# Final feed-forward phase: mix and residual sum divided between the Vector and GpSimd engines, with the normalise order and its waits rearranged

A Trainium2 kernel in raw Bass, reviewed for correctness before it was run.

## The reference

~~~python
import numpy as np
import jax
import jax.numpy as jnp
def _softmax(x, axis=-1):
    return jax.nn.softmax(x, axis=axis)
def _gelu(x):
    return jax.nn.gelu(x, approximate=True)
def _silu(x):
    return jax.nn.silu(x)
def _sigmoid(x):
    return jax.nn.sigmoid(x)
def _layernorm(x, axis=-1, eps=1e-05):
    m = jnp.mean(x, axis=axis, keepdims=True)
    v = jnp.var(x, axis=axis, keepdims=True)
    return (x - m) / jnp.sqrt(v + eps)
def _scatter_add(tgt, idx, src, axis=0):
    return tgt.at[idx].add(src)
def _segment_sum(src, seg, n):
    return jax.ops.segment_sum(src, seg, n)
kernel_name = 'mk_macaron_d1_jaxref_r8_d34b66'
def setup_inputs(seed: int=0):
    np.random.seed(seed)
    _w = jnp.asarray
    def _L0_attn_setup():
        import jax, jax.numpy as jnp
        import numpy as np
        from jax import lax
        H, KVH, D, CHUNK = (32, 8, 128, 128)
        ROPE_THETA = 10000.0
        RMS_EPS = 1e-05
        def _rope_tables(L):
            inv_freq = 1.0 / ROPE_THETA ** (jnp.arange(0, D, 2, dtype=jnp.float32) / D)
            ang = jnp.arange(L, dtype=jnp.float32)[:, None] * inv_freq
            cos = jnp.concatenate([jnp.cos(ang), jnp.cos(ang)], axis=-1)[:, None, :]
            sin = jnp.concatenate([jnp.sin(ang), jnp.sin(ang)], axis=-1)[:, None, :]
            return (cos, sin)
        def _apply_rope(x, cos, sin):
            half = D // 2
            rot = jnp.concatenate([-x[..., half:], x[..., :half]], axis=-1)
            return x * cos + rot * sin
        key = jax.random.key(seed)
        ks = jax.random.split(key, 10)
        B, L, HID = (1, 512, 512)
        s = lambda fan: 1.0 / np.sqrt(fan)
        return {'hidden_states': jax.random.normal(ks[0], (B, L, HID), jnp.float32), 'Wq': jax.random.normal(ks[1], (H * D, HID), jnp.float32) * s(HID), 'Wk': jax.random.normal(ks[2], (KVH * D, HID), jnp.float32) * s(HID), 'Wv': jax.random.normal(ks[3], (KVH * D, HID), jnp.float32) * s(HID), 'Wo': jax.random.normal(ks[4], (HID, H * D), jnp.float32) * s(H * D), 'Wg': jax.random.normal(ks[5], (H * D, HID), jnp.float32) * (s(HID) * 2 ** (-2.5)), 'Win': jax.random.normal(ks[6], (H, HID), jnp.float32) * s(HID), 'dt_bias': jnp.zeros((H,), jnp.float32), 'A_log_bias': jnp.log(jax.random.uniform(ks[7], (H,), jnp.float32, 1.0, 16.0)), 'gnorm_w': jnp.ones((D,), jnp.float32)}
    _L0_attn_in = _L0_attn_setup()
    def _L0_ffn_setup():
        import jax, jax.numpy as jnp
        import numpy as np
        K_TOP = 8
        key = jax.random.key(seed)
        k1, k2, k3 = jax.random.split(key, 3)
        B, S, H, E = (4, 512, 512, 64)
        hidden_states = jax.random.normal(k1, (B, S, H), dtype=jnp.float32)
        router_weight = jax.random.normal(k2, (E, H), dtype=jnp.float32)
        router_bias = jnp.zeros((E,), dtype=jnp.float32)
        expert_bias = jax.random.normal(k3, (E, H), dtype=jnp.float32) * 0.1
        return {'hidden_states': hidden_states, 'router_weight': router_weight, 'router_bias': router_bias, 'expert_bias': expert_bias}
    _L0_ffn_in = _L0_ffn_setup()
    _d = {'L0_attn_hidden_states': _L0_attn_in['hidden_states'], 'L0_attn_Wq': _L0_attn_in['Wq'], 'L0_attn_Wk': _L0_attn_in['Wk'], 'L0_attn_Wv': _L0_attn_in['Wv'], 'L0_attn_Wo': _L0_attn_in['Wo'], 'L0_attn_Wg': _L0_attn_in['Wg'], 'L0_attn_Win': _L0_attn_in['Win'], 'L0_attn_dt_bias': _L0_attn_in['dt_bias'], 'L0_attn_A_log_bias': _L0_attn_in['A_log_bias'], 'L0_attn_gnorm_w': _L0_attn_in['gnorm_w'], 'L0_ffn_router_weight': _L0_ffn_in['router_weight'], 'L0_ffn_router_bias': _L0_ffn_in['router_bias'], 'L0_ffn_expert_bias': _L0_ffn_in['expert_bias']}
    _x0 = _d['L0_attn_hidden_states']
    _d['L0_attn_hidden_states'] = jax.random.normal(jax.random.fold_in(jax.random.key(seed), 1), (1, 2048, 512), dtype=_x0.dtype)
    del _x0
    return _d
def reference(L0_attn_hidden_states, L0_attn_Wq, L0_attn_Wk, L0_attn_Wv, L0_attn_Wo, L0_attn_Wg, L0_attn_Win, L0_attn_dt_bias, L0_attn_A_log_bias, L0_attn_gnorm_w, L0_ffn_router_weight, L0_ffn_router_bias, L0_ffn_expert_bias):
    def _L0_attn_ref(hidden_states, Wq, Wk, Wv, Wo, Wg, Win, dt_bias, A_log_bias, gnorm_w):
        import jax, jax.numpy as jnp
        import numpy as np
        from jax import lax
        H, KVH, D, CHUNK = (32, 8, 128, 128)
        ROPE_THETA = 10000.0
        RMS_EPS = 1e-05
        def _rope_tables(L):
            inv_freq = 1.0 / ROPE_THETA ** (jnp.arange(0, D, 2, dtype=jnp.float32) / D)
            ang = jnp.arange(L, dtype=jnp.float32)[:, None] * inv_freq
            cos = jnp.concatenate([jnp.cos(ang), jnp.cos(ang)], axis=-1)[:, None, :]
            sin = jnp.concatenate([jnp.sin(ang), jnp.sin(ang)], axis=-1)[:, None, :]
            return (cos, sin)
        def _apply_rope(x, cos, sin):
            half = D // 2
            rot = jnp.concatenate([-x[..., half:], x[..., :half]], axis=-1)
            return x * cos + rot * sin
        B, L, HID = hidden_states.shape
        NC = L // CHUNK
        q = (hidden_states @ Wq.T).reshape(B, L, H, D)
        k = (hidden_states @ Wk.T).reshape(B, L, KVH, D)
        v = (hidden_states @ Wv.T).reshape(B, L, KVH, D)
        cos, sin = _rope_tables(L)
        q = _apply_rope(q, cos, sin)
        k = _apply_rope(k, cos, sin)
        k = jnp.repeat(k, H // KVH, axis=2)
        v = jnp.repeat(v, H // KVH, axis=2)
        dt = jax.nn.softplus(hidden_states @ Win.T + dt_bias)
        A = -jnp.exp(A_log_bias)
        g = dt * A
        def chunked(t):
            return t.transpose(0, 2, 1, 3).reshape(B, H, NC, CHUNK, D)
        qc, kc = (chunked(q), chunked(k))
        xc = chunked(v * dt[..., None])
        gc = g.transpose(0, 2, 1).reshape(B, H, NC, CHUNK)
        G = jnp.cumsum(gc, axis=-1)
        scores = jnp.einsum('bhnid,bhnjd->bhnij', qc, kc)
        idx = jnp.arange(CHUNK)
        causal = idx[:, None] >= idx[None, :]
        decay = jnp.where(causal, jnp.exp(G[..., :, None] - G[..., None, :]), 0.0)
        y_intra = jnp.einsum('bhnij,bhnjd->bhnid', scores * decay, xc)
        Glast = G[..., -1:]
        k_dec = kc * jnp.exp(Glast - G)[..., None]
        cstates = jnp.einsum('bhnjd,bhnje->bhnde', k_dec, xc)
        chunk_decay = jnp.exp(G[..., -1])
        def step(state, inp):
            dec, cs = inp
            return (state * dec + cs, state)
        init = jnp.zeros((B, H, D, D), hidden_states.dtype)
        _, prev = lax.scan(step, init, (chunk_decay.transpose(2, 0, 1)[..., None, None], cstates.transpose(2, 0, 1, 3, 4)))
        prev = prev.transpose(1, 2, 0, 3, 4)
        y_inter = jnp.einsum('bhnid,bhnde->bhnie', qc * jnp.exp(G)[..., None], prev)
        y = (y_intra + y_inter).reshape(B, H, L, D).transpose(0, 2, 1, 3)
        rms = jnp.sqrt(jnp.mean(jnp.square(y), axis=-1, keepdims=True) + RMS_EPS)
        y = y / rms * gnorm_w
        gate = (hidden_states @ Wg.T).reshape(B, L, H, D)
        y = y * (gate * jax.nn.sigmoid(gate))
        return y.reshape(B, L, H * D) @ Wo.T
    def _L0_ffn_ref(hidden_states, router_weight, router_bias, expert_bias):
        import jax, jax.numpy as jnp
        import numpy as np
        K_TOP = 8
        B, S, H = hidden_states.shape
        E = router_weight.shape[0]
        T = B * S
        flat = hidden_states.reshape(T, H)
        logits = jnp.einsum('th,eh->te', flat, router_weight) + router_bias
        scores = jax.nn.softmax(logits, axis=-1)
        topk_w, topk_idx = jax.lax.top_k(scores, K_TOP)
        w_sum = topk_w.sum(axis=-1, keepdims=True)
        w_dense = jnp.zeros((T, E), dtype=scores.dtype).at[jnp.arange(T)[:, None], topk_idx].add(topk_w)
        bias_mix = jnp.einsum('te,eh->th', w_dense, expert_bias)
        out = flat * w_sum + bias_mix
        return out.reshape(B, S, H)
    x = L0_attn_hidden_states
    x = x + 0.5 * _L0_ffn_ref(_layernorm(x, axis=-1), L0_ffn_router_weight, L0_ffn_router_bias, L0_ffn_expert_bias)
    x = x + _L0_attn_ref(_layernorm(x, axis=-1), L0_attn_Wq, L0_attn_Wk, L0_attn_Wv, L0_attn_Wo, L0_attn_Wg, L0_attn_Win, L0_attn_dt_bias, L0_attn_A_log_bias, L0_attn_gnorm_w)
    x = x + 0.5 * _L0_ffn_ref(_layernorm(x, axis=-1), L0_ffn_router_weight, L0_ffn_router_bias, L0_ffn_expert_bias)
    return x
_drawn_inputs = setup_inputs
def setup_inputs(seed=0):
    import zlib
    import numpy as np
    out = dict(_drawn_inputs(seed))
    spreads = {'L0_attn_dt_bias': (0.0, 0.8),
     'L0_attn_gnorm_w': (1.0, 0.6),
     'L0_ffn_router_bias': (0.0, 0.8)}
    factors = {'L0_attn_Win': 2.755, 'L0_attn_A_log_bias': 3.496}
    for name, (base, spread) in spreads.items():
        noise = np.random.default_rng([zlib.crc32(name.encode()), seed]).standard_normal(out[name].shape)
        drawn = base * np.exp(spread * noise) if base else spread * noise
        out[name] = jnp.asarray(drawn.astype(out[name].dtype))
    for name, factor in factors.items():
        out[name] = (out[name] * factor).astype(out[name].dtype)
    return out
~~~

## The kernel before

This version passed the check below.

Parts that the change does not touch are left out, as marked.

~~~python
from contextlib import ExitStack
import numpy as np
import concourse.bass as bass
from concourse import mybir
F32 = mybir.dt.float32
BF16 = mybir.dt.bfloat16
ALU = mybir.AluOpType
ACT = mybir.ActivationFunctionType
AX = mybir.AxisListType
P = 128
HID = 512
KT = HID // P
H, KVH = 32, 8
G = H // KVH
L = 2048
NCH = L // P
BLK = 4
TB = BLK * P
NB = L // TB
NE = 64
TOPK = 8
EPS = 1e-5
GW = G * P
NPIECE = 2 + 3 * G
PK, PQ, PV_, PG, PO = 0, 1, 1 + G, 2 + G, 2 + 2 * G
NFILL = 2 + 2 * G
FILLS = {0: {"A": 0, "B": 1, "C": 2}, 1: {"A": 3, "B": 4, "C": 5}, 2: {"A": 6, "B": 7}, 3: {"A": 8, "C": 9}}
EARLY = {10: (0, 1), 11: (3, 4), 12: (6,), 13: (8,)}
MID = {10: (2,), 11: (5,), 12: (7,), 13: (9,)}
N_EARLY = sum(len(i) for i in EARLY.values())
FIRST = len(FILLS[0])
# ... lines 32 to 58 left out
def build(nc, x, cos, sin, masks, wall, rwt, rb, eb2, wint, dtb, alog, gn, out):
    with ExitStack() as ctx:
        def sb(name, shape, dt=F32):
            return ctx.enter_context(nc.sbuf_tensor(name, shape, dt))
        class Sem:
            def __init__(self, name, per=0, before=0, free=0):
                self.sem = ctx.enter_context(nc.semaphore(name))
# ... lines 66 to 69 left out
        ACC = sb("ACC", [P, NCH, HID])
        XTH = sb("XTH", [P, KT, L], BF16)
        XTL = sb("XTL", [P, KT, L], BF16)
        COS = sb("COS", [P, L])
        SIN = sb("SIN", [P, L])
        WH = sb("WH", [P, NPIECE, HID], BF16)
        WL = sb("WL", [P, NPIECE, HID], BF16)
        STAGE = sb("STAGE", [P, 2, HID])
        EG = sb("EG", [P, NCH * H])
        WJ = sb("WJ", [P, NCH * H])
        DT = sb("DT", [P, NCH * H])
        DCH = sb("DCH", [P, NCH * H])
        GH = sb("GH", [P, NCH * H], BF16)
        GL = sb("GL", [P, NCH * H], BF16)
        IDF = sb("IDF", [P, P])
        MB = sb("MB", [P, 3, P], BF16)
        DM = sb("DM", [P, G, P])
        HALF = sb("HALF", [P, G])
        EPSC = sb("EPSC", [P, G])
        GNH = sb("GNH", [P, 1])
        RWT = sb("RWT", [P, KT, NE])
        RB = sb("RB", [P, NE])
        EBH = sb("EBH", [P, HID], BF16)
        EBL = sb("EBL", [P, HID], BF16)
        BS = sb("BS", [P, 2, BLK, 6])
        MV = sb("MV", [P, 2, BLK, 2])
        VE = sb("VE", [P, 2, BLK])
        RSTD = sb("RSTD", [P, 2, BLK])
        NMR = sb("NMR", [P, 2, BLK])
        BANK = [ctx.enter_context(nc.psum_tensor(f"B{i}", [P, 512], F32)) for i in range(8)]
        RING = BANK[0:2]
        B_S, B_D, B_PV, B_IN, B_CS, B_T = BANK[2:8]
        LOGITS, TURNED, MIX, DOTS = BANK[0], BANK[1], BANK[2:6], BANK[6]
        def memory(stack, tensors):
            return [stack.enter_context(nc.sbuf_tensor(name, shape, dt)) for name, shape, dt in tensors]
        with ExitStack() as over:
            MASKS, ONES, DTB, ALOG, SPD, GF = memory(over, (
                ("MASKS", [P, 3, P], F32), ("ONES", [P, P], F32), ("DTB", [P, H], F32), ("ALOG", [P, H], F32),
                ("SPD", [P, 2, 7, BLK * H], F32), ("GF", [P, NCH * H], F32)))
        MH = sb("MH", [P, G, P], BF16)
        ML = sb("ML", [P, G, P], BF16)
        PF = sb("PF", [P, GW])
        PH = sb("PH", [P, 2, GW], BF16)
        PL = sb("PL", [P, 2, GW], BF16)
        WVF = sb("WVF", [P, G, P])
        WVH = sb("WVH", [P, GW], BF16)
        WVL = sb("WVL", [P, GW], BF16)
        YF = sb("YF", [P, GW])
        SQ = sb("SQ", [P, G, P])
        SS = sb("SS", [P, G])
        RM = sb("RM", [P, G])
        RR = sb("RR", [P, G])
        ZTH = sb("ZTH", [P, GW], BF16)
        ZTL = sb("ZTL", [P, GW], BF16)
        ST = sb("ST", [P, GW])
        STH = sb("STH", [P, GW], BF16)
        STL = sb("STL", [P, GW], BF16)
# ... lines 127 to 136 left out
        QS = sb("QS", [P, 2, TB])
        QF = sb("QF", [P, 2, TB])
        QH = sb("QH", [P, 2, G, TB], BF16)
        QL = sb("QL", [P, 2, G, TB], BF16)
        KH = sb("KH", [P, 2, TB], BF16)
        KL = sb("KL", [P, 2, TB], BF16)
        KDH = sb("KDH", [P, 2, TB], BF16)
        KDL = sb("KDL", [P, 2, TB], BF16)
        VF = sb("VF", [P, 2, TB])
        VH = sb("VH", [P, 2, TB], BF16)
        VL = sb("VL", [P, 2, TB], BF16)
        G2 = sb("G2", [P, BLK + 1, GW])
        KF = sb("KF", [P, TB])
        TH = sb("TH", [P, GW])
        LTF, TRIF = MASKS[:, 0, :], MASKS[:, 1, :]
        LTB, TRIB, IDB = MB[:, 0, :], MB[:, 1, :], MB[:, 2, :]
# ... lines 153 to 196 left out
        f_mv, f_ve, f_rstd, f_nmr = ([Sem(f"{n}{w}", 1) for w in range(2)] for n in ("f_mv", "f_ve", "f_rstd", "f_nmr"))
        f_bs, f_xn = ([Sem(f"{n}{w}", 4) for w in range(2)] for n in ("f_bs", "f_xn"))
        f_tp, f_xnt, f_lg, f_mx, f_mr, f_nm, f_ex = (Sem(n, k) for n, k in (
            ("f_tp", 4), ("f_xnt", 4), ("f_lg", 1), ("f_mx", 1), ("f_mr", 1), ("f_nm", 1), ("f_ex", 1)))
        f_gate, f_l = Sem("f_gate", 9), Sem("f_l", 1)
        f_wt, f_wtc, f_mix, f_ax, f_acc = (Sem(n, k) for n, k in (
            ("f_wt", 1), ("f_wtc", 1), ("f_mix", 4), ("f_ax", 4), ("f_acc", 4)))
        f_tp2, f_xth, f_xtl = (Sem(n, 4) for n in ("f_tp2", "f_xth", "f_xtl"))
        d_dot, d_x, d_abs, d_e, d_e2, d_g, d_gh, d_gl, d_cum, d_exp, d_wj = (Sem(n, 1) for n in (
# ... lines 206 to 225 left out
        def v_use(b):
            return ring_order(False)[("F", b - 1, PV_)] if b else PV_ - NFILL - FIRST
        def gate_use(b):
            return ring_order(False)[("F", b - 1, NFILL - 1)] if b else -1 - FIRST
        def k_use(b):
            return turn_order(False)[("K", b - 1)] if b else -1
        @block.sync
        def _(sp):
# ... lines 234 to 242 left out
            def load_weights(g):
                for i in range(NPIECE):
                    if 2 <= i < PO + 2:
                        signal, k = wl_of(i - 2)
                        sp.wait_ge(signal.sem, signal.at(g, k))
                    else:
                        sp.wait_ge(wol_ready.sem, wol_ready.at(g, (i - 2 - PO) if i > PO else i - 2))
                    sp.dma_start(STAGE[:, i % 2, :], wall[g, i] if isinstance(g, int)
                                 else wall[bass.ds(g, 1), i].rearrange("a p n -> (a p) n")).then_inc(w_landed[i % 2].sem, 16)
            load_weights(0)
            with sp.Fori(1, KVH) as g:
                load_weights(g)
            for k in range(NB):
                sp.wait_ge(f_acc.sem, f_acc.at(NB + k, 3))
                sp.dma_start(out[k], ACC[:, k * BLK:(k + 1) * BLK, :]).then_inc(out_sent.sem, 16)
            sp.wait_ge(out_sent.sem, 16 * NB)
        def chunks_of(f):
            return ACC[:, f % NB * BLK:(f % NB + 1) * BLK, :]
        def dve_stats(dve, w, f, chunks=range(BLK)):
            if w == 0 and f < NB:
                dve.wait_ge(x_landed[f].sem, 16)
            if w == 1:
                dve.wait_ge(f_acc.sem, f_acc.at(f, 3))
            if f:
                dve.wait_ge(f_nmr[w].sem, f_nmr[w].at(f - 1, 0))
            A = chunks_of(f)
# ... lines 269 to 272 left out
            dve.wait_ge(f_bs[w].sem, f_bs[w].at(f, BLK - 1))
            for i in range(BLK):
                ins = nc.vector.bn_aggr(MV[:, w, i, :], BS[:, w, i, :])
            ins.then_inc(f_mv[w].sem, 1)
        def pool_rstd(pool, w, f):
            pool.wait_ge(f_mv[w].sem, f_mv[w].at(f, 0))
            if f:
                pool.wait_ge(f_xn[w].sem, f_xn[w].at(f - 1, 3))
            nc.gpsimd.tensor_tensor(VE[:, w, :], MV[:, w, :, 1], EPSC[:, :], ALU.add)
            nc.gpsimd.tensor_scalar(NMR[:, w, :], MV[:, w, :, 0], -1.0, None, ALU.mult).then_inc(f_ve[w].sem, 1)
            pool.wait_ge(f_ve[w].sem, f_ve[w].at(f, 0))
            nc.gpsimd.tensor_tensor(RSTD[:, w, :], VE[:, w, :], HALF[:, 0:BLK], ALU.pow).then_inc(f_rstd[w].sem, 1)
            pool.wait_ge(f_rstd[w].sem, f_rstd[w].at(f, 0))
            nc.gpsimd.tensor_tensor(NMR[:, w, :], NMR[:, w, :], RSTD[:, w, :], ALU.mult).then_inc(f_nmr[w].sem, 1)
        def act_normalise(act, w, f):
            act.wait_ge(f_nmr[w].sem, f_nmr[w].at(f, 0))
            if w == 1:
                act.wait_ge(f_ax.sem, f_ax.at(f, 3))
            elif 2 <= f < NB + 2:
                act.wait_ge(f_tp2.sem, f_tp2.at(min(f - 2, NB - 1), 3))
            elif f >= NB + 2:
                act.wait_ge(f_ax.sem, f_ax.at(f - 2, 3))
            A = chunks_of(f)
            for i in range(BLK):
                nc.scalar.activation(XN[:, f % 2, i, :], A[:, i, :], ACT.Identity, bias=NMR[:, w, i:i + 1],
                                     scale=RSTD[:, w, i:i + 1]).then_inc(f_xn[w].sem, 1)
        def pe_turn(pe, f):
            for i in range(BLK):
                pe.wait_ge(f_xn[0].sem, f_xn[0].at(f, i))
                if 2 <= f < NB:
                    pe.wait_ge(f_xtl.sem, f_xtl.at(f - 2, i))
                elif f >= NB + 2:
                    pe.wait_ge(f_acc.sem, f_acc.at(f - 2, i))
                elif f % NB:
                    pe.wait_ge(f_xnt.sem, f_xnt.at(f - 1, i))
                for k in range(KT):
                    ins = nc.tensor.transpose(MIX[i][:, k * P:(k + 1) * P], XN[:, f % 2, i, k * P:(k + 1) * P], IDF[:, :])
                ins.then_inc(f_tp.sem, 1)
        def act_turned(act, f):
            for i in range(BLK):
                act.wait_ge(f_tp.sem, f_tp.at(f, i))
                nc.scalar.activation(XNT[:, i, :], MIX[i][:, :], ACT.Copy).then_inc(f_xnt.sem, 1)
        def pe_logits(pe, f):
            if f:
                pe.wait_ge(f_l.sem, f_l.at(f - 1, 0))
            for i in range(BLK):
                pe.wait_ge(f_xnt.sem, f_xnt.at(f, i))
                for k in range(KT):
                    ins = nc.tensor.matmul(LOGITS[:, i * NE:(i + 1) * NE], XNT[:, i, k * P:(k + 1) * P], RWT[:, k, :],
                                           start=(k == 0), stop=(k == KT - 1))
            ins.then_inc(f_lg.sem, 1)
        def dve_gate(dve, f):
            dve.wait_ge(f_lg.sem, f_lg.at(f, 0))
            nc.vector.tensor_tensor(LG[:, :, :], LOGITS[:, 0:BLK * NE].rearrange("p (b e) -> p b e", b=BLK),
                                    RB[:, None, :].broadcast_to([P, BLK, NE]), ALU.add).then_inc(f_l.sem, 1)
            dve.wait_ge(f_l.sem, f_l.at(f, 0))
            for i in range(BLK):
# ... lines 330 to 339 left out
            dve.wait_ge(f_ex.sem, f_ex.at(f, 0))
            nc.vector.tensor_reduce(SUM[:, :], EX[:, :, :], AX.X, ALU.add).then_inc(f_gate.sem, 1)
            nc.vector.tensor_tensor(WU[:, :, :], MK[:, :, :], EX[:, :, :], ALU.mult).then_inc(f_gate.sem, 1)
            dve.wait_ge(f_gate.sem, f_gate.at(f, 1))
            nc.vector.reciprocal(RC[:, :], SUM[:, :]).then_inc(f_gate.sem, 1)
            dve.wait_ge(f_gate.sem, f_gate.at(f, 2))
            nc.vector.tensor_reduce(S8[:, :], WU[:, :, :], AX.X, ALU.add).then_inc(f_gate.sem, 1)
            dve.wait_ge(f_gate.sem, f_gate.at(f, 3))
            nc.vector.tensor_scalar(HRC[:, :], RC[:, :], 0.5, None, ALU.mult).then_inc(f_gate.sem, 1)
            dve.wait_ge(f_gate.sem, f_gate.at(f, 5))
            nc.vector.tensor_tensor(WN[:, :, :], WU[:, :, :], HRC[:, :, None].broadcast_to([P, BLK, NE]), ALU.mult).then_inc(f_gate.sem, 1)
            nc.vector.tensor_tensor(WS[:, :], S8[:, :], HRC[:, :], ALU.mult)
            dve.wait_ge(f_gate.sem, f_gate.at(f, 6))
            nc.vector.tensor_copy(WHL[:, :, 0:NE], WN[:, :, :]).then_inc(f_gate.sem, 1)
# ... lines 354 to 361 left out
        def pe_weights(pe, f):
            pe.wait_ge(f_gate.sem, f_gate.at(f, 8))
            WTP = TURNED[:, 0:256].bitcast(BF16)
# ... lines 365 to 369 left out
            nc.scalar.activation(WT[:, :, :], TURNED[:, 0:256].bitcast(BF16).rearrange("p (b t) -> p b t", b=BLK),
                                 ACT.Copy).then_inc(f_wtc.sem, 1)
        def pe_mix(pe, f):
            pe.wait_ge(f_wtc.sem, f_wtc.at(f, 0))
            for i in range(BLK):
                if (f + 1) % NB:
                    pe.wait_ge(f_xnt.sem, f_xnt.at(f + 1, i))
                nc.tensor.matmul(MIX[i][:, :], WT[:, i, :], EBH[:, :], start=True, stop=False)
                nc.tensor.matmul(MIX[i][:, :], WT[:, i, :], EBL[:, :], start=False, stop=True).then_inc(f_mix.sem, 1)
        def dve_scaled(dve, f):
            A = chunks_of(f)
            dve.wait_ge(f_xn[0].sem, f_xn[0].at(f, 3))
            for i in range(BLK):
                nc.vector.scalar_tensor_tensor(A[:, i, :], XN[:, f % 2, i, :], WS[:, i:i + 1], A[:, i, :],
                                               ALU.mult, ALU.add).then_inc(f_ax.sem, 1)
        def dve_add(dve, f):
            A = chunks_of(f)
            for i in range(BLK):
                dve.wait_ge(f_ax.sem, f_ax.at(f, i))
                dve.wait_ge(f_mix.sem, f_mix.at(f, i))
                nc.vector.tensor_tensor(A[:, i, :], A[:, i, :], MIX[i][:, :], ALU.add).then_inc(f_acc.sem, 1)
        def pe_turn2(pe, f):
            for i in range(BLK):
                pe.wait_ge(f_xn[1].sem, f_xn[1].at(f, i))
                pe.wait_ge(f_acc.sem, f_acc.at(f, i))
                for k in range(KT):
                    ins = nc.tensor.transpose(MIX[i][:, k * P:(k + 1) * P], XN[:, f % 2, i, k * P:(k + 1) * P], IDF[:, :])
                ins.then_inc(f_tp2.sem, 1)
        def pe_dt(pe, f):
            for i in range(BLK):
                pe.wait_ge(f_xtl.sem, f_xtl.at(f, i))
                tok = f * TB + i * P
                for k in range(KT):
                    ins = mm3(DOTS[:, (f * BLK + i) * H:(f * BLK + i + 1) * H],
                              XTH[:, k, tok:tok + P], XTL[:, k, tok:tok + P], WINH[:, k, :], WINL[:, k, :],
                              k == 0, k == KT - 1)
            ins.then_inc(d_dot.sem, 1)
        def act_turned2(act, f):
            for i in range(BLK):
                act.wait_ge(f_tp2.sem, f_tp2.at(f, i))
                nc.scalar.activation(XTH[:, :, f * TB + i * P:f * TB + (i + 1) * P],
                                     MIX[i][:, :].rearrange("p (k t) -> p k t", k=KT), ACT.Copy).then_inc(f_xth.sem, 1)
        def dve_turned2(dve, f):
            for i in range(BLK):
                dve.wait_ge(f_xth.sem, f_xth.at(f, i))
                tok = f * TB + i * P
                nc.vector.tensor_tensor(XTL[:, :, tok:tok + P], MIX[i][:, :].rearrange("p (k t) -> p k t", k=KT),
                                        XTH[:, :, tok:tok + P], ALU.subtract).then_inc(f_xtl.sem, 1)
        BH = BLK * H
# ... lines 419 to 423 left out
        def dve_dt_in(dve, f):
            dve.wait_ge(d_dot.sem, d_dot.at(f, 0))
            nc.vector.tensor_tensor(rows(SPX[:, f % 2]), rows(DOTS[:, f * BH:(f + 1) * BH]), by_head(DTB), ALU.add).then_inc(d_x.sem, 1)
            dve.wait_ge(d_x.sem, d_x.at(f, 0))
            nc.vector.scalar_tensor_tensor(SPA[:, f % 2], SPX[:, f % 2], -1.0, SPX[:, f % 2], ALU.mult, ALU.max).then_inc(d_abs.sem, 1)
# ... lines 429 to 431 left out
        def dve_dt(dve, f):
            dve.wait_ge(d_e.sem, d_e.at(f, 0))
            nc.vector.tensor_scalar(SP2[:, f % 2], SPE[:, f % 2], 2.0, None, ALU.add).then_inc(d_e2.sem, 1)
            dve.wait_ge(d_e2.sem, d_e2.at(f, 0))
            nc.vector.reciprocal(SPR[:, f % 2], SP2[:, f % 2]).then_inc(d_series.sem, 1)
# ... lines 437 to 445 left out
            for i, d in enumerate((15, 13, 11, 9, 7, 5, 3)):
                dve.wait_ge(d_series.sem, d_series.at(f, 3 + i))
                nc.vector.scalar_tensor_tensor(p, p, 1.0 / d, y, ALU.add, ALU.mult).then_inc(d_series.sem, 1)
            dve.wait_ge(d_series.sem, d_series.at(f, 10))
            nc.vector.scalar_tensor_tensor(p, p, 1.0, s, ALU.add, ALU.mult).then_inc(d_series.sem, 1)
            dve.wait_ge(d_series.sem, d_series.at(f, 11))
            nc.vector.scalar_tensor_tensor(DT[:, cols], p, 2.0, x_, ALU.mult, ALU.add).then_inc(d_series.sem, 1)
            dve.wait_ge(d_series.sem, d_series.at(f, 12))
            dve.wait_ge(a_ready.sem, 1)
            nc.vector.scalar_tensor_tensor(rows(GF[:, cols]), rows(DT[:, cols]), -1.0, by_head(ALOG), ALU.mult, ALU.mult).then_inc(d_g.sem, 1)
        def pool_dt(pool, f):
            cols = slice(f * BH, (f + 1) * BH)
            pool.wait_ge(d_g.sem, d_g.at(f, 0))
            nc.gpsimd.tensor_copy(GH[:, cols], GF[:, cols]).then_inc(d_gh.sem, 1)
            pool.wait_ge(d_gh.sem, d_gh.at(f, 0))
            nc.gpsimd.tensor_tensor(GL[:, cols], GF[:, cols], GH[:, cols], ALU.subtract).then_inc(d_gl.sem, 1)
        def pe_sums(pe, f):
            pe.wait_ge(d_g.sem, d_g.at(f, 0))
# ... lines 464 to 473 left out
        def pool_wj(pool, f):
            cols = slice(f * BH, (f + 1) * BH)
            pool.wait_ge(d_exp.sem, d_exp.at(f, 0))
            nc.gpsimd.tensor_tensor(WJ[:, cols], WJ[:, cols], DT[:, cols], ALU.mult).then_inc(d_wj.sem, 1)
        @block.tensor
        def _(pe):
# ... lines 480 to 642 left out
        def _(act):
# ... lines 644 to 656 left out
            def last_use(g, i):
                order = ring_order(False)
                act.wait_ge(ring_full.sem, ring_full.at(g, order[("F", NB - 2, i if i <= PV_ else NFILL - 1)]))
            def swap(g, b, j, use):
                sl = (j + 1) % 2
                act.wait_ge(ring_full.sem, ring_full.at(g, use))
                act.wait_ge(qf_ready.sem, qf_ready.at(g, 5 * b + j - (2 if j else 1)))
                nc.scalar.activation(QS[0:64, sl, :], bank(use)[64:128, :], ACT.Copy)
                nc.scalar.activation(QS[64:128, sl, :], bank(use)[0:64, :], ACT.Copy).then_inc(swap_ready.sem, 1)
# ... lines 666 to 720 left out
            for k in range(NB):
# ... lines 722 to 732 left out
                split_hi(0, 3 * k)
                act_normalise(act, 1, k)
                act_turned2(act, k)
                if k + 2 < NB:
                    act_normalise(act, 0, k + 2)
            act_dt_exp(act, NB - 1)
            for item in range(NFILL):
# ... lines 740 to 754 left out
            def step(g, n, last, first=False):
                b, s = divmod(n, BLK)
                ring = ring_order(last)
                def slot(x, part):
                    if x not in filled(n, last):
                        return
                    item = filled(n, last)[x]
                    use = item - FIRST if first else ring[("F", b, item)]
                    if item < PV_:
                        (swap(g, b + 1, item, use) if part == 0 else hi(g, b + 1, item))
                    elif part == 0 and item == PV_:
                        values(g, b + 1, use)
                    elif part == 0:
                        gate(g, b + 1, item - PG, use, use - 1)
                def next_weights(when):
                    for i in () if last else when.get(n, ()):
                        last_use(g, i)
                        split_hi(g + 1, i)
# ... lines 773 to 800 left out
                    for i in range(PO + 2, NPIECE):
                        split_hi(g, i)
                if filled(n, last).get("B", 0) >= PG:
                    slot("B", 0)
                slot("A", 1)
                slot("C", 0)
                slot("B", 1)
                if s == 1 and filled(n, last):
                    keys_hi(g, b + 1)
            step(0, 0, False, True)
            with act.Fori(0, KVH - 1) as g:
                for n in steps(False):
                    step(g, n, False)
            for n in steps(True):
                step(KVH - 1, n, True)
            act_normalise(act, 0, NB)
            zt_hi(KVH - 1, NCH - 1, ring_order(True)[("W", NCH - 2)])
            act_turned(act, NB)
            act_normalise(act, 0, NB + 1)
            for f in range(NB, 2 * NB):
                act_exp(act, f)
                if f + 1 < 2 * NB:
                    act_turned(act, f + 1)
                act_weights(act, f)
                if f + 2 < 2 * NB:
                    act_normalise(act, 0, f + 2)
        @block.gpsimd
        def _(pool):
            for signal in (pl_ready, ql_ready, wvf_ready, wvl_ready, rm_ready):
                pool.sem_inc(signal.sem, signal.free)
            nc.gpsimd.memset(HALF[:, :], -0.5).then_inc(const_pool.sem, 1)
            nc.gpsimd.memset(EPSC[:, :], EPS).then_inc(const_pool.sem, 1)
            pool.wait_ge(const_pool.sem, 2)
            def split_lo(g, i):
                pool.wait_ge(wh_ready.sem, wh_ready.at(g, i))
                nc.gpsimd.tensor_tensor(WL[:, i, :], STAGE[:, i % 2, :], WH[:, i, :], ALU.subtract).then_inc(wl_of(i)[0].sem, 1)
            def times_sin(g, b, j):
                sl = (j + 1) % 2
                pool.wait_ge(swap_ready.sem, swap_ready.at(g, 5 * b + j))
                t0 = b % NB * TB
                nc.gpsimd.tensor_tensor(QS[:, sl, :], QS[:, sl, :], SIN[:, t0:t0 + TB], ALU.mult).then_inc(sin_ready.sem, 1)
            def lo(g, b, j):
                pool.wait_ge(qh_ready.sem, qh_ready.at(g, 5 * b + j))
                if j:
                    ins = nc.gpsimd.tensor_tensor(QL[:, b % 2, j - 1, :], QF[:, (j - 1) % 2, :], QH[:, b % 2, j - 1, :], ALU.subtract)
                else:
                    ins = nc.gpsimd.tensor_tensor(KL[:, b % 2, :], KF[:, :], KH[:, b % 2, :], ALU.subtract)
                ins.then_inc(ql_ready.sem, 1)
            def tab(T, g, n):
                at = n % NCH * H + n // NCH * G
                return T[:, at + g * G:at + (g + 1) * G] if isinstance(g, int) else T[:, bass.ds(g * G + at, G)]
            def masked_g(g, n):
                pool.wait_ge(logdecay_full.sem, logdecay_full.at(g, n - 1))
                tri = TRIB[:, None, :].broadcast_to([P, G, P])
                nc.gpsimd.tensor_tensor(MH[:, :, :], tri, tab(GH, g, n)[:, :, None].broadcast_to([P, G, P]), ALU.mult)
                nc.gpsimd.tensor_tensor(ML[:, :, :], tri, tab(GL, g, n)[:, :, None].broadcast_to([P, G, P]), ALU.mult).then_inc(m_ready.sem, 1)
            def masked_dt(g, n):
                pool.wait_ge(p_ready.sem, p_ready.at(g, n - 1))
                nc.gpsimd.tensor_tensor(DM[:, :, :], TRIB[:, None, :].broadcast_to([P, G, P]),
                                        tab(DT, g, n)[:, :, None].broadcast_to([P, G, P]), ALU.mult).then_inc(dm_ready.sem, 1)
            def weighted_v(g, n):
# ... lines 862 to 866 left out
                if s == 0:
                    pool.wait_ge(v_ready.sem, v_ready.at(g, b))
                nc.gpsimd.tensor_tensor(WVF[:, :, :], VF[:, b % 2, None, s * P:(s + 1) * P].broadcast_to([P, G, P]),
                                            tab(WJ, g, n)[:, :, None].broadcast_to([P, G, P]), ALU.mult).then_inc(wvf_ready.sem, 1)
            def wv_lo(g, n):
# ... lines 872 to 874 left out
                pool.wait_ge(cs_full.sem, cs_full.at(g, cs_event(n - 1)))
                nc.gpsimd.tensor_tensor(WVL[:, :], WVF[:, :, :].rearrange("p h e -> p (h e)"), WVH[:, :], ALU.subtract).then_inc(wvl_ready.sem, 1)
            def p_lo(g, n):
                pool.wait_ge(ph_ready.sem, ph_ready.at(g, n))
                nc.gpsimd.tensor_tensor(PL[:, n % 2, :], PF[:, :], PH[:, n % 2, :], ALU.subtract).then_inc(pl_ready.sem, 1)
            def inv_rms(g, n):
                pool.wait_ge(ss_ready.sem, ss_ready.at(g, n))
                nc.gpsimd.tensor_tensor(RM[:, :], SS[:, :], EPSC[:, :], ALU.add).then_inc(rm_ready.sem, 1)
                pool.wait_ge(rm_ready.sem, rm_ready.at(g, n))
                pool.wait_ge(z_ready.sem, z_ready.at(g, n - 1))
                nc.gpsimd.tensor_tensor(RR[:, :], RM[:, :], HALF[:, :], ALU.pow).then_inc(rr_ready.sem, 1)
            pool_rstd(pool, 0, 0)
            pool_rstd(pool, 0, 1)
            for k in range(NB):
                if k >= 2:
                    pool_wj(pool, k - 2)
                for i in range(max(3 * k - 2, 0), 3 * k + 1):
                    split_lo(0, i)
                pool_rstd(pool, 1, k)
                if k + 2 < NB:
                    pool_rstd(pool, 0, k + 2)
                if k:
                    pool_dt(pool, k - 1)
# ... lines 898 to 914 left out
            def step(g, n, last):
# ... lines 916 to 928 left out
                sine("A")
                if not filled(n, last):
                    inv_rms(g, n)
                if nxt and filled(n, last):
                    wv_lo(g, n + 1)
                if not (last and n >= NCH - 2):
                    masked_dt(g, n + 2)
                if nxt and not filled(n, last):
                    wv_lo(g, n + 1)
                sine("B")
                if filled(n, last):
                    inv_rms(g, n)
                for i in () if last else MID.get(n, ()):
                    split_lo(g + 1, i)
                sine("C")
            step(0, 0, False)
            with pool.Fori(0, KVH - 1) as g:
                for n in steps(False):
                    step(g, n, False)
            for n in steps(True):
                step(KVH - 1, n, True)
            for f in range(NB, 2 * NB):
                pool_rstd(pool, 0, f)
        @block.vector
        def _(dve):
            for signal in (ql2_ready, s_ready, p_ready, qf_ready, ring_free, turn_free, z_ready, wol_ready, inter_read, y_ready, ss_ready,
                           st_ready, stl_ready):
                dve.sem_inc(signal.sem, signal.free)
            dve_stats(dve, 0, 0)
            dve.wait_ge(c_landed.sem, 16 * 9)
            nc.vector.tensor_copy(MB[:, :, :], MASKS[:, :, :]).then_inc(const_dve.sem, 1)
            nc.vector.memset(ONES[:, :], 1.0).then_inc(const_dve.sem, 1)
            nc.vector.tensor_scalar(GNH[:, :], GN[:, :], 0.5, None, ALU.mult).then_inc(const_dve.sem, 1)
            dve.wait_ge(const_act.sem, 2)
            nc.vector.tensor_tensor(EBL[:, :], EBF[:, :], EBH[:, :], ALU.subtract).then_inc(const_dve.sem, 1)
            nc.vector.tensor_tensor(WINL[:, :, :], WINF[:, :, :], WINH[:, :, :], ALU.subtract).then_inc(const_dve.sem, 2)
            dve_stats(dve, 0, 1)
            for k in range(NB):
                dve_gate(dve, k)
                if k:
                    dve_dt_in(dve, k - 1)
                dve_scaled(dve, k)
                dve_add(dve, k)
                dve_stats(dve, 1, k)
                if k:
# ... lines 974 to 980 left out
            def tab(T, g, n):
                at = n % NCH * H + n // NCH * G
                return T[:, at + g * G:at + (g + 1) * G] if isinstance(g, int) else T[:, bass.ds(g * G + at, G)]
            def rotate(g, b, j, use, part):
                dst = QF[:, (j - 1) % 2, :] if j else KF[:, :]
                t0 = b % NB * TB
                if part == 0:
                    dve.wait_ge(swap_ready.sem, swap_ready.at(g, 5 * b + j))
                    dve.wait_ge(qh_ready.sem, qh_ready.at(g, 5 * b + j - 2))
                    if j <= 1:
                        dve.wait_ge(ql_ready.sem, ql_ready.at(g, 2 * b - 2 + j))
                    else:
                        dve.wait_ge(ql2_ready.sem, ql2_ready.at(g, 3 * b + j - 3))
                    if j == 0:
                        dve.wait_ge(kt_full.sem, kt_full.at(g, b - 1))
                    nc.vector.tensor_tensor(dst, bank(use)[:, :], COS[:, t0:t0 + TB], ALU.mult).then_inc(ring_free.sem, 1)
                else:
                    dve.wait_ge(ring_free.sem, ring_free.at(g, use))
                    dve.wait_ge(sin_ready.sem, sin_ready.at(g, 5 * b + j))
                    nc.vector.tensor_tensor(dst, dst, QS[:, (j + 1) % 2, :], ALU.add).then_inc(qf_ready.sem, 1)
            def q_lo(g, b, j):
                dve.wait_ge(qh_ready.sem, qh_ready.at(g, 5 * b + j))
# ... lines 1003 to 1008 left out
            def silu2(g, b, s, use):
                dve.wait_ge(tanh_ready.sem, tanh_ready.at(g, 4 * b + s))
                slot_of = s + b % 2 * (s == BLK - 1)
                dve.wait_ge(z_ready.sem, z_ready.at(g, 4 * (b - (2 if s == BLK - 1 else 1)) + s))
                nc.vector.scalar_tensor_tensor(G2[:, slot_of, :], TH[:, :], 1.0, bank(use)[:, :], ALU.add, ALU.mult).then_inc(ring_free.sem, 1)
            def keys_lo(g, b):
                dve.wait_ge(kdh_ready.sem, kdh_ready.at(g, b))
# ... lines 1016 to 1025 left out
            def combine(g, n):
# ... lines 1027 to 1036 left out
                dve.wait_ge(intra_full.sem, intra_full.at(g, n))
                nc.vector.tensor_tensor(YF[:, :], B_PV[:, :], YF[:, :], ALU.add).then_inc(y_ready.sem, 1)
            def update_state(g, n):
                if n % NCH == NCH - 1:
# ... lines 1041 to 1058 left out
            def sum_squares(g, n):
                dve.wait_ge(sq_ready.sem, sq_ready.at(g, n))
                dve.wait_ge(rm_ready.sem, rm_ready.at(g, n - 1))
                nc.vector.tensor_reduce(SS[:, :], SQ[:, :, :], AX.X, ALU.add).then_inc(ss_ready.sem, 1)
            def gated(g, n):
                b, s = divmod(n, BLK)
# ... lines 1065 to 1083 left out
            def add_out(g, n, use):
                dve.wait_ge(ring_full.sem, ring_full.at(g, use))
                nc.vector.tensor_tensor(ACC[:, n % NCH, :], ACC[:, n % NCH, :], bank(use)[:, :], ALU.add).then_inc(ring_free.sem, 1)
            for item in range(NFILL):
                use = item - NFILL - FIRST
# ... lines 1089 to 1101 left out
            def step(g, n, last, first=False):
                b, s = divmod(n, BLK)
                ring = ring_order(last)
                def slot(x, part):
                    if x not in filled(n, last):
                        return
                    item = filled(n, last)[x]
                    use = item - FIRST if first else ring[("F", b, item)]
                    if item < PV_:
                        rotate(g, b + 1, item, use, part)
# ... lines 1112 to 1117 left out
                if not first and filled(n - 1, last):
                    before = filled(n - 1, last)
                    if (n - 1) % BLK == 0:
                        rotate(g, (n - 1) // BLK + 1, before["C"], -1 if n == 1 else ring[("F", (n - 1) // BLK, before["C"])], 1)
                        q_lo(g, (n - 1) // BLK + 1, before["B"])
                        q_lo(g, (n - 1) // BLK + 1, before["C"])
                    elif (n - 1) % BLK == 1:
                        q_lo(g, (n - 1) // BLK + 1, before["B"])
                for i in () if last else EARLY.get(n, ()):
                    w_lo(g + 1, i)
                if n == 1:
# ... lines 1129 to 1150 left out
                if n == 1:
                    for k in range(2, G):
                        wo_lo(g, k)
                slot("C", 0)
                slot("B", 1)
                gated(g, n)
                if s == 1 and filled(n, last):
                    keys_lo(g, b + 1)
                if not first:
                    add_out(g, n - 1, ring[("W", n - 1)])
            step(0, 0, False, True)
            with dve.Fori(0, KVH - 1) as g:
                for n in steps(False):
                    step(g, n, False)
            for n in steps(True):
                step(KVH - 1, n, True)
            zt_lo(KVH - 1, NCH - 1, ring_order(True)[("W", NCH - 2)])
            dve_stats(dve, 0, NB + 1)
            add_out(KVH - 1, NCH - 1, ring_order(True)[("W", NCH - 1)])
            for f in range(NB, 2 * NB):
                dve_gate(dve, f)
                dve_scaled(dve, f)
                if f + 2 < 2 * NB:
                    dve_stats(dve, 0, f + 2)
                dve_add(dve, f)
def constants():
    f = np.float32
    inv = f(1.0) / np.power(f(10000.0), np.arange(0, P, 2, dtype=f) / f(P), dtype=f)
    ang = np.arange(L, dtype=f)[None, :] * np.concatenate([inv, inv])[:, None]
    cos, sin = np.cos(ang, dtype=f), np.sin(ang, dtype=f)
    sin[:P // 2] *= f(-1.0)
    t = np.arange(P)
    masks = np.concatenate([(t[:, None] > t[None, :]), (t[:, None] <= t[None, :]), (t[:, None] == t[None, :])], 1).astype(f)
    return cos, sin, masks
def kernel(**inputs):
    import concourse.bacc as bacc
    from concourse.bass_utils import run_bass_kernel_spmd
    a = {k.replace("L0_attn_", "").replace("L0_ffn_", ""): np.asarray(v) for k, v in inputs.items()}
    def by_tile(w):
        return w.reshape(w.shape[0], KT, P).transpose(2, 1, 0)
    cos, sin, masks = constants()
    wall = np.empty((KVH, NPIECE, P, HID), a["Wq"].dtype)
    for g in range(KVH):
        wall[g, PK] = by_tile(a["Wk"][g * P:(g + 1) * P]).reshape(P, HID)
        wall[g, PV_] = by_tile(a["Wv"][g * P:(g + 1) * P]).reshape(P, HID)
        for h in range(G):
# ... lines 1197 to 1209 left out
    aps = [nc.dram_tensor(k, v.shape, mybir.dt.from_np(v.dtype), kind="ExternalInput").ap() for k, v in arrays.items()]
    o = nc.dram_tensor("out", (NB, P, BLK, HID), F32, kind="ExternalOutput").ap()
# ... lines 1212 to 1215 left out
~~~

## The change

In blocks `NB` to `2*NB-1` the change takes one of the two accumulator passes off the Vector engine. `dve_mixed` forms `XN*WS + MIX` in place in `XN`, and GpSimd then adds that tile into `ACC` with `pool_sum`. Waits that protect `MIX` move to `f_ax`, and waits that protect `XN` move to `f_acc`. GpSimd computes the statistics of block `f + 2` before its sums, and in the last block the four sums are shared by both engines so that the tail is shorter.

~~~diff
--- before.py
+++ after.py
@@ -290,9 +290,9 @@
                 act.wait_ge(f_ax.sem, f_ax.at(f, 3))
             elif 2 <= f < NB + 2:
                 act.wait_ge(f_tp2.sem, f_tp2.at(min(f - 2, NB - 1), 3))
             elif f >= NB + 2:
-                act.wait_ge(f_ax.sem, f_ax.at(f - 2, 3))
+                act.wait_ge(f_acc.sem, f_acc.at(f - 2, 3))
             A = chunks_of(f)
             for i in range(BLK):
                 nc.scalar.activation(XN[:, f % 2, i, :], A[:, i, :], ACT.Identity, bias=NMR[:, w, i:i + 1],
                                      scale=RSTD[:, w, i:i + 1]).then_inc(f_xn[w].sem, 1)
@@ -301,9 +301,9 @@
                 pe.wait_ge(f_xn[0].sem, f_xn[0].at(f, i))
                 if 2 <= f < NB:
                     pe.wait_ge(f_xtl.sem, f_xtl.at(f - 2, i))
                 elif f >= NB + 2:
-                    pe.wait_ge(f_acc.sem, f_acc.at(f - 2, i))
+                    pe.wait_ge(f_ax.sem, f_ax.at(f - 2, i))
                 elif f % NB:
                     pe.wait_ge(f_xnt.sem, f_xnt.at(f - 1, i))
                 for k in range(KT):
                     ins = nc.tensor.transpose(MIX[i][:, k * P:(k + 1) * P], XN[:, f % 2, i, k * P:(k + 1) * P], IDF[:, :])
@@ -387,8 +387,22 @@
             for i in range(BLK):
                 dve.wait_ge(f_ax.sem, f_ax.at(f, i))
                 dve.wait_ge(f_mix.sem, f_mix.at(f, i))
                 nc.vector.tensor_tensor(A[:, i, :], A[:, i, :], MIX[i][:, :], ALU.add).then_inc(f_acc.sem, 1)
+        def dve_mixed(dve, f):
+            dve.wait_ge(f_xn[0].sem, f_xn[0].at(f, 3))
+            for i in range(BLK):
+                dve.wait_ge(f_mix.sem, f_mix.at(f, i))
+                nc.vector.scalar_tensor_tensor(XN[:, f % 2, i, :], XN[:, f % 2, i, :], WS[:, i:i + 1], MIX[i][:, :],
+                                               ALU.mult, ALU.add).then_inc(f_ax.sem, 1)
+        def pool_sum(pool, f, i):
+            pool.wait_ge(f_ax.sem, f_ax.at(f, i))
+            A = chunks_of(f)
+            nc.gpsimd.tensor_tensor(A[:, i, :], A[:, i, :], XN[:, f % 2, i, :], ALU.add).then_inc(f_acc.sem, 1)
+        def dve_sum(dve, f, i):
+            dve.wait_ge(f_ax.sem, f_ax.at(f, i))
+            A = chunks_of(f)
+            nc.vector.tensor_tensor(A[:, i, :], A[:, i, :], XN[:, f % 2, i, :], ALU.add).then_inc(f_acc.sem, 1)
         def pe_turn2(pe, f):
             for i in range(BLK):
                 pe.wait_ge(f_xn[1].sem, f_xn[1].at(f, i))
                 pe.wait_ge(f_acc.sem, f_acc.at(f, i))
@@ -818,13 +832,13 @@
             act_turned(act, NB)
             act_normalise(act, 0, NB + 1)
             for f in range(NB, 2 * NB):
                 act_exp(act, f)
+                if NB + 1 < f + 1 < 2 * NB:
+                    act_normalise(act, 0, f + 1)
                 if f + 1 < 2 * NB:
                     act_turned(act, f + 1)
                 act_weights(act, f)
-                if f + 2 < 2 * NB:
-                    act_normalise(act, 0, f + 2)
         @block.gpsimd
         def _(pool):
             for signal in (pl_ready, ql_ready, wvf_ready, wvl_ready, rm_ready):
                 pool.sem_inc(signal.sem, signal.free)
@@ -946,10 +960,15 @@
                 for n in steps(False):
                     step(g, n, False)
             for n in steps(True):
                 step(KVH - 1, n, True)
+            pool_rstd(pool, 0, NB)
+            pool_rstd(pool, 0, NB + 1)
             for f in range(NB, 2 * NB):
-                pool_rstd(pool, 0, f)
+                if f + 2 < 2 * NB:
+                    pool_rstd(pool, 0, f + 2)
+                for i in range(0, BLK, 2 if f == 2 * NB - 1 else 1):
+                    pool_sum(pool, f, i)
         @block.vector
         def _(dve):
             for signal in (ql2_ready, s_ready, p_ready, qf_ready, ring_free, turn_free, z_ready, wol_ready, inter_read, y_ready, ss_ready,
                            st_ready, stl_ready):
@@ -1168,12 +1187,13 @@
             dve_stats(dve, 0, NB + 1)
             add_out(KVH - 1, NCH - 1, ring_order(True)[("W", NCH - 1)])
             for f in range(NB, 2 * NB):
                 dve_gate(dve, f)
-                dve_scaled(dve, f)
                 if f + 2 < 2 * NB:
                     dve_stats(dve, 0, f + 2)
-                dve_add(dve, f)
+                dve_mixed(dve, f)
+            for i in range(1, BLK, 2):
+                dve_sum(dve, 2 * NB - 1, i)
 def constants():
     f = np.float32
     inv = f(1.0) / np.power(f(10000.0), np.arange(0, P, 2, dtype=f) / f(P), dtype=f)
     ang = np.arange(L, dtype=f)[None, :] * np.concatenate([inv, inv])[:, None]
~~~

## The check

The check is the build for the chip, then a run in the instruction-level simulator with its race detector on. The run must end, and the outputs must be finite and agree with the reference within bounds. The ways it can end:

A. it passes
B. a data race: two accesses to the same memory (SBUF, PSUM or DRAM) that nothing orders, a PSUM bank conflict among them
C. a semaphore race: a wait that different increments can meet, or an increment or clear that is not ordered with a wait and can change what the wait sees
D. deadlock or hang: instructions wait on each other for ever, whether the build finds the cycle, the simulator stops, or the run times out
E. NaN or inf turns up in an output or on the way
F. wrong values: finite, but they differ from the reference by more than the check allows
G. a read of memory that was never written or still holds another tile's data, or an access out of bounds
H. the build refuses the kernel: no space, an operand or instruction that the hardware rules do not allow, or a check of the builder such as low-precision accumulation
I. the chip stops the program with an error

## The review, before the run

The omitted body of `Sem.at` is taken as `4*f + i + 1` for `f_ax` and `f_acc`, which fits `Sem(n, 4)` and every use shown.

**MIX banks.** `dve_mixed` is now the only vector reader of `MIX[i]`, and it increments `f_ax`. `pe_turn` for f = 6, 7 waits `f_ax.at(f - 2, i)`, which is the right signal. `pe_mix(7)` has no `f_xnt` wait. It follows `f_wtc(7)`, hence `f_gate(7)`, which the Vector engine issues after `dve_mixed(6)`. Safe.

**XN in place.** `pe_turn(f)` must have read XN before `dve_mixed(f)` overwrites it. The chain `f_tp`, `f_xnt`, `f_lg`, `dve_gate` orders this. `act_normalise(f)` for f = 6, 7 waits `f_acc.at(f - 2, 3)`, so `pool_sum` has finished reading the slot. Safe.

**ACC.** `pool_sum(f, i)` follows `f_ax(f, i)`, which follows `f_xn[0].at(f, 3)`, so the normalise has read the block. `dve_stats(f + 2)` reads another block. Safe.

**WS.** It is written before the last `f_gate` increments. `dve_mixed` also waits on `f_mix`, which depends on `f_gate.at(f, 8)`. The next overwrite comes after self-waits in `dve_gate(f + 1)`. Safe.

**Operand rules and numerics.** `scalar_tensor_tensor` has one PSUM input, and `pool_sum` touches SBUF only, as the Trainium skill's PSUM page requires. All operands are fp32, and only the order of additions differs.

**Progress.**
- Pool runs rstd 4, 5, 6, sums of 4, rstd 7, sums of 5, 6, 7.
- `pool_rstd(7)` needs `f_xn[0].at(6, 3)`. That comes from `act_normalise(6)`, which needs `f_acc.at(4, 3)` = 20, already given by the sums of 4.
- `act_normalise(7)` needs 24, given by the sums of 5.
- `act_normalise(f + 1)` now follows `act_exp(f)`, so the unseen tensor program must issue `pe_logits(f)` before `pe_turn(f + 1)`. That is the natural order, but it is not shown.

**f_acc, counted.** Blocks 0 to 3 give 16 increments from the Vector engine, and blocks 4 to 6 give 17 to 28 from GpSimd. The handover at 16 is ordered by `f_ax`. In block 7 there are two producers:
- GpSimd gives two: `for i in range(0, BLK, 2 if f == 2 * NB - 1 else 1)`.
- The Vector engine gives two: `dve_sum(dve, 2 * NB - 1, i)` for i = 1, 3.

The final wait, `f_acc.at(7, 3)` = 32, is the full total and is sound. The sync engine's wait for k = 2 is `f_acc.at(6, 3)` = 28, and it needs all four GpSimd sums of block 6.

Nothing orders those sums before `dve_sum(7, 1)`. That instruction needs `f_ax(7, 1)`, hence `f_xn(7, 3)` and `f_mix(7, 1)`. `act_normalise(7)` waits only `f_acc.at(5, 3)` = 24, `pe_turn(7)` waits only `f_ax.at(5, i)`, and `pool_rstd(7)` precedes the sums of block 5. No part of block 7's path waits for `pool_sum(6, *)`.

With GpSimd at 26, the increments of `dve_sum(7, 1)` and `dve_sum(7, 3)` bring the value to 28. `out[2]` would then be sent while chunks 2 and 3 of `ACC` block 2 are still being summed. In likely timing, `dve_gate(7)` gives GpSimd time to finish, so the values would probably be right. The order is not guaranteed, and a detector that checks which increments can meet a wait should report it. In places the kernel keeps one semaphore per producing engine, for example `ql_ready` and `ql2_ready`.

The place that deserves the least trust is the shared `f_acc` in block 7 against the output wait for block 6. If the detector reports the memory side instead, the label would be B.

Chances: A 11%, B 9%, C 70%, D 6%, E 1%, F 1%, G 1%, H 1%, I 0%.

Forecast: C.

## The result

The version failed with a semaphore race.

~~~text
SemaphoreRace: DVE (I-10721) increments semaphore 172:f_acc from 30 to 31 and is not ordered after SP (I-215)'s wait for it >= 28, which can be met by Pool (I-7767) (incremented it to 25), Pool (I-7769) (incremented it to 26), Pool (I-7771) (incremented it to 27), Pool (I-7773) (incremented it to 28) and also by Pool (I-7767) (incremented it to 25), Pool (I-7769) (incremented it to 26), Pool (I-7771) (incremented it to 27) and this update: on hardware the wait may pass after either.
~~~

## The repair

A later version passed the same check. Against the failing version:

~~~diff
--- before.py
+++ after.py
@@ -392,22 +392,18 @@
             dve.wait_ge(f_xn[0].sem, f_xn[0].at(f, 3))
             for i in range(BLK):
                 dve.wait_ge(f_mix.sem, f_mix.at(f, i))
                 nc.vector.scalar_tensor_tensor(XN[:, f % 2, i, :], XN[:, f % 2, i, :], WS[:, i:i + 1], MIX[i][:, :],
                                                ALU.mult, ALU.add).then_inc(f_ax.sem, 1)
         def pool_sum(pool, f, i):
             pool.wait_ge(f_ax.sem, f_ax.at(f, i))
             A = chunks_of(f)
             nc.gpsimd.tensor_tensor(A[:, i, :], A[:, i, :], XN[:, f % 2, i, :], ALU.add).then_inc(f_acc.sem, 1)
-        def dve_sum(dve, f, i):
-            dve.wait_ge(f_ax.sem, f_ax.at(f, i))
-            A = chunks_of(f)
-            nc.vector.tensor_tensor(A[:, i, :], A[:, i, :], XN[:, f % 2, i, :], ALU.add).then_inc(f_acc.sem, 1)
         def pe_turn2(pe, f):
             for i in range(BLK):
                 pe.wait_ge(f_xn[1].sem, f_xn[1].at(f, i))
                 pe.wait_ge(f_acc.sem, f_acc.at(f, i))
                 for k in range(KT):
                     ins = nc.tensor.transpose(MIX[i][:, k * P:(k + 1) * P], XN[:, f % 2, i, k * P:(k + 1) * P], IDF[:, :])
                 ins.then_inc(f_tp2.sem, 1)
         def pe_dt(pe, f):
             for i in range(BLK):
@@ -960,19 +956,19 @@
                 for n in steps(False):
                     step(g, n, False)
             for n in steps(True):
                 step(KVH - 1, n, True)
             pool_rstd(pool, 0, NB)
             pool_rstd(pool, 0, NB + 1)
             for f in range(NB, 2 * NB):
                 if f + 2 < 2 * NB:
                     pool_rstd(pool, 0, f + 2)
-                for i in range(0, BLK, 2 if f == 2 * NB - 1 else 1):
+                for i in range(BLK if f + 1 < 2 * NB else 0):
                     pool_sum(pool, f, i)
         @block.vector
         def _(dve):
             for signal in (ql2_ready, s_ready, p_ready, qf_ready, ring_free, turn_free, z_ready, wol_ready, inter_read, y_ready, ss_ready,
                            st_ready, stl_ready):
                 dve.sem_inc(signal.sem, signal.free)
             dve_stats(dve, 0, 0)
             dve.wait_ge(c_landed.sem, 16 * 9)
             nc.vector.tensor_copy(MB[:, :, :], MASKS[:, :, :]).then_inc(const_dve.sem, 1)
@@ -1184,21 +1180,23 @@
             for n in steps(True):
                 step(KVH - 1, n, True)
             zt_lo(KVH - 1, NCH - 1, ring_order(True)[("W", NCH - 2)])
             dve_stats(dve, 0, NB + 1)
             add_out(KVH - 1, NCH - 1, ring_order(True)[("W", NCH - 1)])
             for f in range(NB, 2 * NB):
                 dve_gate(dve, f)
                 if f + 2 < 2 * NB:
                     dve_stats(dve, 0, f + 2)
-                dve_mixed(dve, f)
-            for i in range(1, BLK, 2):
-                dve_sum(dve, 2 * NB - 1, i)
+                if f + 1 < 2 * NB:
+                    dve_mixed(dve, f)
+            dve_scaled(dve, 2 * NB - 1)
+            dve.wait_ge(f_acc.sem, f_acc.at(2 * NB - 2, 3))
+            dve_add(dve, 2 * NB - 1)
 def constants():
     f = np.float32
     inv = f(1.0) / np.power(f(10000.0), np.arange(0, P, 2, dtype=f) / f(P), dtype=f)
     ang = np.arange(L, dtype=f)[None, :] * np.concatenate([inv, inv])[:, None]
     cos, sin = np.cos(ang, dtype=f), np.sin(ang, dtype=f)
     sin[:P // 2] *= f(-1.0)
     t = np.arange(P)
     masks = np.concatenate([(t[:, None] > t[None, :]), (t[:, None] <= t[None, :]), (t[:, None] == t[None, :])], 1).astype(f)
     return cos, sin, masks
~~~

## Which parts matter

Each of these was run through the same check:

- only the part of the repair at lines 969 to 969 (from `for i in range(0, BLK, 2 if f == 2 * NB - 1 else 1):`) of the failing version: failed with a semaphore race, as before
- only the part of the repair at lines 1193 to 1195 (from `dve_mixed(dve, f)`) of the failing version: failed with a data race ("RaceCondition: Single-core race (core 0) / READ(ACC) without proper synchronization with prior op WRITE(ACC) which is Pool instruction #1350, but this READ is only synchronized with Pool instructions through #1349. / Prior Instruction I-7775 :  PL TensorTensor wait:S[f_ax]>=29 out=[dt.float32@ACC_set+6144:[[8192, 128], [1, 512]]] in=[dt.float32@ACC_set+6144:[[8192, 128], [1, 512]], dt.float32@XN_set+2048:[[4096, 128], [1, 512]]] op=AluOpType.add  update:S[f_acc]++1")
- the repair without its part at lines 401 to 404 (from `def dve_sum(dve, f, i):`) of the failing version: passed the check
- the repair without its part at lines 969 to 969 (from `for i in range(0, BLK, 2 if f == 2 * NB - 1 else 1):`) of the failing version: failed with a data race ("RaceCondition: Single-core race (core 0) / READ(ACC) without proper synchronization with prior op WRITE(ACC) which is Pool instruction #1350, but this READ is only synchronized with Pool instructions through #1349. / Prior Instruction I-7775 :  PL TensorTensor wait:S[f_ax]>=29 out=[dt.float32@ACC_set+6144:[[8192, 128], [1, 512]]] in=[dt.float32@ACC_set+6144:[[8192, 128], [1, 512]], dt.float32@XN_set+2048:[[4096, 128], [1, 512]]] op=AluOpType.add  update:S[f_acc]++1")

## Why

**The counts.** `f_acc` is incremented four times per block. Blocks 0 to 3 bring it to 16 through the Vector engine. `pool_sum` then gives 17–20 in block 4, 21–24 in block 5 and 25–28 in block 6. The message's Pool increments to 25, 26, 27 and 28 are therefore the four sums of block 6.

SP's wait for `>= 28` is `sp.wait_ge(f_acc.sem, f_acc.at(NB + k, 3))` with k = 2. It guards the DMA of `out[2]`, which reads the chunks that block 6 sums into `ACC`.

**The fault.** After its loop the Vector engine runs `dve_sum(dve, 2 * NB - 1, i)` for i = 1 and 3. Each instance increments the same `f_acc`. Its only explicit wait is `dve.wait_ge(f_ax.sem, f_ax.at(f, i))`, and `f_ax` of block 7 is incremented by the Vector engine itself in `dve_mixed`.

Nothing behind that point waits for the sums of block 6:
- `act_normalise(7)` waits for `f_acc.at(5, 3)` = 24.
- `pe_turn(7)` waits for `f_ax.at(5, i)`.
- `pool_rstd(7)` stands before the sums of block 5 in GpSimd's order.

So three Pool increments, to 27, and one Vector increment can also make 28. That is the second set in the message. SP could then pass while one sum of block 6 is outstanding.

In the simulated run GpSimd was ahead: the reported increment went from 30 to 31. The check objects to an order that was possible, not to one that happened.

**What removes it.** The part at lines 1193 to 1195 replaces the tail with `dve_scaled`, then `dve.wait_ge(f_acc.sem, f_acc.at(2 * NB - 2, 3))`, then `dve_add`. The wait is for 28, so each Vector increment of block 7 comes after all four of block 6. This is a cure, because 28 can again only mean that block 6 is summed.

**What its partner does.** Line 969 stops GpSimd from summing in block 7. Alone it leaves the semaphore race, so GpSimd's two increments in block 7 are not needed for the fault.

Without it, the new tail fails with a data race. `dve_scaled` raises `f_ax` to 29, which wakes the Pool addition waiting for `S[f_ax]>=29`. That addition writes `ACC_set+6144`. With 512 elements per chunk this is chunk 12, the first chunk of block 7. A read of `ACC` there is synchronised only through the preceding Pool instruction. Line 969 therefore makes the new tail consistent and does not cure the original fault. Both parts are needed together in this repair.

**What is inert.** Deleting the definition of `dve_sum` at lines 401 to 404 has no bearing: the repair passed without that deletion.

**Not settled.** No run isolates the wait for 28 from the return to `dve_scaled` and `dve_add`. A smaller repair by the counts would keep the split and put that wait before the `dve_sum` loop (not run). Whether the reported increment belongs to i = 1 or i = 3, and which instruction makes the unsynchronised read in the partial runs, is not printed.

## On a chip

It could do harm: if a sum of block 6 were still outstanding on GpSimd when the `dve_sum` increments came, SP could start the DMA of `out[2]` while a chunk of `ACC` still lacked its last addition, and that output could be wrong with nothing in the code to flag it. This rests on the code, on the message's own words "on hardware the wait may pass after either", and on the Trainium skill's page "Trainium Architecture — The Big Picture", which says that the engines run in parallel and are synchronised only by semaphores. The simulated run had already passed 28 when the reported increment came, so how likely the bad order is on a chip is not shown.

## The review in hindsight

The review was right in cause and letter. The deciding step was to go beyond the final total and ask which earlier wait the new increments could satisfy: "No part of block 7's path waits for `pool_sum(6, *)`." It got there by following the Vector engine's dependencies back through `act_normalise(7)`, `pe_turn(7)` and `pool_rstd(7)` and by giving the waits on `f_acc` their numbers. The check that 32 increments meet the last wait of 32 comes out sound and, taken alone, would have hidden the fault.

The review's example has GpSimd at 26 and two Vector increments; the tool's has GpSimd at 27 and one. Both come from the same missing order. The review leads up to that passage with "In block 7 there are two producers". The run with only the change at line 969 shows that GpSimd's share of block 7 is not needed for the race, which fits the review's sentence that nothing orders the sums of block 6 before `dve_sum(7, 1)`. Its assumed formula for `Sem.at` is borne out by the printed values 28 and 29. No real flaw shows.

## What to carry to other kernels

When a second engine begins to increment a counting semaphore, checking that the total meets the last wait is not enough. For each earlier wait that may still be pending, ask whether the new increments could replace one that it was meant to count; if so, order the new producer's increments after the ones that wait counts, as the repair does by waiting for 28. When work moves back from one engine to the other, also remove the old engine's share: a signal that is still raised, here `f_ax`, can wake it to write the same memory.
